# Row-spectra high/low split cut into four column parts per chunk, spread over the row steps on the Scalar and Vector engines

A Trainium2 kernel in raw Bass, reviewed for correctness before it was run.

## The reference

~~~python
import numpy as np
import jax
import jax.numpy as jnp
def _softmax(x, axis=-1):
    return jax.nn.softmax(x, axis=axis)
def _gelu(x):
    return jax.nn.gelu(x, approximate=True)
def _silu(x):
    return jax.nn.silu(x)
def _sigmoid(x):
    return jax.nn.sigmoid(x)
def _layernorm(x, axis=-1, eps=1e-5):
    m = jnp.mean(x, axis=axis, keepdims=True)
    v = jnp.var(x, axis=axis, keepdims=True)
    return (x - m) / jnp.sqrt(v + eps)
def _scatter_add(tgt, idx, src, axis=0):
    return tgt.at[idx].add(src)
def _segment_sum(src, seg, n):
    return jax.ops.segment_sum(src, seg, n)
kernel_name = 'mk_conv_preact_d2_conv_nhwc32_3b29c3'
def setup_inputs(seed: int = 0):
    np.random.seed(seed)
    _w = jnp.asarray
    def _rec_inputs():
        import jax
        import jax.numpy as jnp
        _gk = jax.random.key(seed)
        x = -7.109e-05 + 0.9999 * jax.random.normal(jax.random.fold_in(_gk, 1), (8, 512, 512, 32), jnp.float32)
        return x
    x = _rec_inputs()
    def _L0_conv_setup():
        import jax, jax.numpy as jnp
        import numpy as np
        B, H, Wd, C = (8, 512, 512, 32)
        MODES = 32
        key = jax.random.key(seed)
        k1, k2 = jax.random.split(key)
        x = jax.random.normal(k1, (B, H, Wd, C), dtype=jnp.float32)
        scale = (2.0 / (C + C)) ** 0.5
        W = jax.random.normal(k2, (MODES, MODES, C, C), dtype=jnp.float32) * scale
        return {'x': x, 'W': W}
    _L0_conv_all = _L0_conv_setup()
    _L0_conv_in = {k: v for k, v in _L0_conv_all.items() if k in ('W', )}
    del _L0_conv_all
    def _L1_conv_setup():
        import jax, jax.numpy as jnp
        import numpy as np
        from jax import lax
        K = 5
        PAD = K - 1
        PAD_L = PAD // 2
        PAD_R = PAD - PAD_L
        def _mvcnn_down(inputs, w, b):
            kernel = jnp.transpose(w[:, :, 0, :], (1, 0, 2))
            def conv_row(x):
                return lax.conv_general_dilated(x, kernel, window_strides=(1,), padding=[(PAD_L, PAD_R)], dimension_numbers=('NWC', 'WIO', 'NWC'))
            rows = jnp.transpose(inputs, (1, 0, 2, 3))
            def step(carry, row):
                x = row + carry
                r = jax.nn.relu(conv_row(x) + b)
                return (r, r)
            init = jnp.zeros_like(rows[0])
            _, out_rows = lax.scan(step, init, rows)
            return jnp.transpose(out_rows, (1, 0, 2, 3))
        key = jax.random.key(seed)
        k1, k2 = jax.random.split(key)
        B, H, W, C = (16, 256, 256, 32)
        inputs = jax.random.normal(k1, (B, H, W, C), dtype=jnp.float32)
        w = jax.random.normal(k2, (C, K, 1, C), dtype=jnp.float32) * 0.05
        b = jnp.zeros((C,), dtype=jnp.float32)
        return {'inputs': inputs, 'w': w, 'b': b}
    _L1_conv_all = _L1_conv_setup()
    _L1_conv_in = {k: v for k, v in _L1_conv_all.items() if k in ('w', 'b', )}
    del _L1_conv_all
    return {
        "x": x,
        "L0_conv_W": _L0_conv_in["W"],
        "L1_conv_w": _L1_conv_in["w"],
        "L1_conv_b": _L1_conv_in["b"],
    }
def reference(x, L0_conv_W, L1_conv_w, L1_conv_b):
    import jax
    import jax.numpy as jnp
    def _L0_conv_ref(x, W):
        import jax, jax.numpy as jnp
        import numpy as np
        B, H, Wd, C = (8, 512, 512, 32)
        MODES = 32
        modes = W.shape[0]
        h, w = (x.shape[1], x.shape[2])
        xf = jnp.fft.rfft2(x, axes=(1, 2))
        low = xf[:, :modes, :modes, :]
        out_low = jnp.einsum('bxyc,xycd->bxyd', low, W.astype(xf.dtype))
        out_f = jnp.pad(out_low, ((0, 0), (0, xf.shape[1] - modes), (0, xf.shape[2] - modes), (0, 0)))
        return jnp.fft.irfft2(out_f, s=(h, w), axes=(1, 2))
    def _L1_conv_ref(inputs, w, b):
        import jax, jax.numpy as jnp
        import numpy as np
        from jax import lax
        K = 5
        PAD = K - 1
        PAD_L = PAD // 2
        PAD_R = PAD - PAD_L
        def _mvcnn_down(inputs, w, b):
            kernel = jnp.transpose(w[:, :, 0, :], (1, 0, 2))
            def conv_row(x):
                return lax.conv_general_dilated(x, kernel, window_strides=(1,), padding=[(PAD_L, PAD_R)], dimension_numbers=('NWC', 'WIO', 'NWC'))
            rows = jnp.transpose(inputs, (1, 0, 2, 3))
            def step(carry, row):
                x = row + carry
                r = jax.nn.relu(conv_row(x) + b)
                return (r, r)
            init = jnp.zeros_like(rows[0])
            _, out_rows = lax.scan(step, init, rows)
            return jnp.transpose(out_rows, (1, 0, 2, 3))
        return _mvcnn_down(inputs, w, b)
    def _gn(v, G=16, eps=1e-5):
        B_, H_, W_, C_ = v.shape
        g = v.reshape(B_, H_, W_, G, C_ // G)
        m = jnp.mean(g, axis=(1, 2, 4), keepdims=True)
        s = jnp.var(g, axis=(1, 2, 4), keepdims=True)
        return ((g - m) / jnp.sqrt(s + eps)).reshape(v.shape)
    def _ln_c(v, eps=1e-6):
        m = jnp.mean(v, axis=-1, keepdims=True)
        s = jnp.var(v, axis=-1, keepdims=True)
        return (v - m) / jnp.sqrt(s + eps)
    def _ln_t(v, eps=1e-5):
        m = jnp.mean(v, axis=-1, keepdims=True)
        s = jnp.var(v, axis=-1, keepdims=True)
        return (v - m) / jnp.sqrt(s + eps)
    def _to_tokens(v):
        B_, H_, W_, C_ = v.shape
        return v.reshape(B_, H_ * W_, C_)
    def _from_tokens(t, like):
        return t.reshape(like.shape)
    x = x + _L0_conv_ref(_gn(x), L0_conv_W)
    x = x + _L1_conv_ref(_gn(x), L1_conv_w, L1_conv_b)
    return x
_drawn_inputs = setup_inputs
def setup_inputs(seed=0):
    import zlib
    import numpy as np
    out = dict(_drawn_inputs(seed))
    spreads = {'L1_conv_b': (0.0, 0.1)}
    factors = {}
    for name, (base, spread) in spreads.items():
        noise = np.random.default_rng([zlib.crc32(name.encode()), seed]).standard_normal(out[name].shape)
        drawn = base * np.exp(spread * noise) if base else spread * noise
        out[name] = jnp.asarray(drawn.astype(out[name].dtype))
    for name, factor in factors.items():
        out[name] = (out[name] * factor).astype(out[name].dtype)
    return out
~~~

## The kernel before

This version passed the check below.

~~~python
from contextlib import ExitStack
import concourse.bass as bass
import numpy as np
from concourse import mybir
F32 = mybir.dt.float32
F32R = mybir.dt.float32r
ALU = mybir.AluOpType
ACT = mybir.ActivationFunctionType
AX = mybir.AxisListType
P = 128
BANK = 512
M = 32
GN_EPS = 1e-5
def table_layout(H):
    sizes = [("dft_h", H // P * 64), ("dft_w", 2 * 4 * 64), ("idft_h", H), ("idft_w", 4 * P),
             ("ident", P), ("ones", P), ("dc", P), ("cross", P), ("power", P), ("power0", P),
             ("same_group16", 16), ("same_group32", 32)]
    at, cols = 0, {}
    for name, n in sizes:
        cols[name] = (at, n)
        at += n
    return cols, at
def tables(H, W):
    cols, total = table_layout(H)
    out = np.zeros((P, total))
    def put(name, rows, values):
        at, n = cols[name]
        out[rows, at:at + n] = values.reshape(values.shape[0], n)
    every = slice(0, P)
    p, k = np.arange(P), np.arange(M)
    h = (np.arange(H // P)[None, :] * P + p[:, None])[:, :, None] * k * (2 * np.pi / H)
    put("dft_h", every, np.concatenate([np.cos(h), np.sin(h)], -1))
    w = (np.arange(4)[None, :] * P + p[:, None])[:, :, None] * k * (2 * np.pi / W)
    put("dft_w", every, np.stack([np.concatenate([np.cos(w), -np.sin(w)], -1),
                                  np.concatenate([-np.sin(w), -np.cos(w)], -1)], 1))
    a = k[:, None] * np.arange(H) * (2 * np.pi / H)
    put("idft_h", every, np.concatenate([np.cos(a), np.sin(a)] * 2, 0))
    N = H * W
    twice = np.where(k == 0, 1.0, 2.0)
    pos = 4 * np.arange(P)[None, :] + np.arange(4)[:, None]
    a = k[:, None, None] * pos * (2 * np.pi / W)
    t = twice[:, None, None] / N * np.stack([np.cos(a), -np.sin(a)])
    t = t.reshape(64, 4 * P)
    put("idft_w", every, np.concatenate([t, t], 0))
    put("ident", every, np.eye(P))
    put("ones", every, np.ones((P, P)))
    rows = slice(0, 64)
    wide = np.ones((1, P))
    dc = np.zeros((64, 1))
    dc[0] = 1
    put("dc", rows, dc * wide)
    put("cross", rows, np.tile(2 * twice / N, 2)[:, None] * wide)
    put("power", rows, np.tile(np.where(k == 0, 0.5, 2.0) / N, 2)[:, None] * wide)
    p0 = np.zeros((64, 1))
    p0[0], p0[M] = 0.5 / N, -0.5 / N
    put("power0", rows, p0 * wide)
    group = (p % 32) // 2
    put("same_group16", every, (group[:, None] == np.arange(16)).astype(float))
    put("same_group32", every, (group[:, None] == np.arange(32) // 2).astype(float))
    return out.astype(np.float32)
def conv_preact_pair(nc, x, spec_w, conv_w, conv_b, tab, out):
    B, H, W, C = x.shape
    assert (B, W, C) == (8, 512, 32) and H % P == 0
    HH = H // P
    G = 2
    BG = B // G
    ROW = W * C
    TW = 32
    TILES = W // 2 // TW
    TILE = 2 * TW * C
    SQ_ACT = 10
    SQ_DVE = 16 - SQ_ACT
    CH = 4
    CHUNKS = H // CH
    V_DVE = C // 4
    V_ACT = C - V_DVE
    STEPS = 16
    N2 = float(2 * H * W)
    x_tiles = x.rearrange("b (hh p) (half i w) c -> b i hh p half (w c)", p=P, half=2, i=TILES)
    x_rows = x.rearrange("b h (j q) c -> b j h (q c)", q=4)
    out_rows = out.rearrange("b h (j q) c -> b j h (q c)", q=4)
    X_dram = nc.dram_tensor("modes_in", (B, 64, C, M), F32, kind="Internal").ap()
    O_dram = nc.dram_tensor("modes_out", (2 * B, M, M, C), F32, kind="Internal").ap()
    V_dram = nc.dram_tensor("row_spectra", (CHUNKS, 64, B, CH * C), F32, kind="Internal").ap()
    ctx = ExitStack()
    with ctx:
        def sb(name, cols):
            return ctx.enter_context(nc.sbuf_tensor(name, [P, cols], F32))
        def sem(name):
            return ctx.enter_context(nc.semaphore(name))
        cols, total = table_layout(H)
        T = sb("tables", total)
        def table(name, lo=0, hi=P):
            at, n = cols[name]
            return T[lo:hi, at:at + n]
        KB = 256
        arena = sb("arena", 164 * KB)
        def region(kb, size_kb):
            return arena[:, kb * KB:(kb + size_kb) * KB]
        tile = [region(32 * s, 8 * HH).rearrange("p (hh n) -> p hh n", hh=HH) for s in range(2)]
        Z = region(64, 32).rearrange("p (c w) -> p c w", c=C)
        ZT = region(96, 16).rearrange("p (c k) -> p c k", c=C)
        X = region(128, 32).rearrange("p (b n) -> p b n", b=B)
        sq = sb("sq", B * TILES * 16)
        SQ = TILE * HH // 16
        squares_act = [region(160 + 2 * s, 2)[:, 0:SQ].rearrange("p (w c) -> p w c", c=2) for s in range(2)]
        squares_dve = [sb(f"squares_dve{s}", SQ).rearrange("p (w c) -> p w c", c=2) for s in range(2)]
        spec = region(0, 32)
        O_part = region(32, 32)
        XC = region(112, 16).rearrange("p (r n) -> p r n", r=2 * B)
        O = region(96, 32).rearrange("p (b n) -> p b n", b=B)
        LV = [region(64 + 16 * s, 16).rearrange("p (m d) -> p m d", d=C) for s in range(2)]
        VH = H // 2
        VS = [region(32 * s, H // 16).rearrange("p (h d) -> p h d", d=C) for s in range(2)]
        prod = region(160, 4)
        x_in = [region(64 + 16 * s, 16).rearrange("p (b h n) -> p b h n", b=B, h=CH) for s in range(2)]
        x1 = [region(16 * s, 16).rearrange("p (b h n) -> p b h n", b=B, h=CH) for s in range(4)]
        gx = [region(96 + 16 * s, 16).rearrange("p (b h n) -> p b h n", b=B, h=CH) for s in range(2)]
        Vc = [region(128 + 4 * s, 4) for s in range(2)]
        r = [[region(136 + 4 * g + 2 * s, 2) for s in range(2)] for g in range(G)]
        u = [arena[:, 144 * KB + g * BG * 130:144 * KB + (g + 1) * BG * 130]
             .rearrange("p (b j) -> p b j", b=BG) for g in range(G)]
        V_parts = [ctx.enter_context(nc.sbuf_tensor(f"V_parts{s}", [P, G * BANK], F32R)) for s in range(2)]
        W_parts = [ctx.enter_context(nc.sbuf_tensor(f"W_parts{s}", [P, 4 * P], F32R)) for s in range(2)]
        conv = sb("conv_w", 4 * 64).rearrange("p (m n) -> p m n", m=4)
        bias, neg_bias = sb("bias", 1), sb("neg_bias", 1)
        small = sb("small", 16 * B).rearrange("p (n b) -> p n b", b=B)
        sumsq = sb("sumsq", 16 * B)
        masked = sb("masked", C * B)
        R1, R2, R3 = sb("R1", C * B), sb("R2", C * B), sb("R3", C * B)
        ps = [ctx.enter_context(nc.psum_tensor(f"ps{i}", [P, BANK], F32)) for i in range(8)]
        tables_in, bias_in, conv_in = sem("tables_in"), sem("bias_in"), sem("conv_in")
        conv_zero = sem("conv_zero")
        spec_in = [sem(f"spec_in{k}") for k in range(8)]
        tile_in = [sem(f"tile_in{s}") for s in range(2)]
        sq_act, sq_dve, squared = sem("sq_act"), sem("sq_dve"), sem("squared")
        rowdft_done, z_copied = sem("rowdft_done"), sem("z_copied")
        zt_done, zt_copied = sem("zt_done"), sem("zt_copied")
        coldft_done, x_copied, x_stored = sem("coldft_done"), sem("x_copied"), sem("x_stored")
        xc_in, xc_scaled = sem("xc_in"), sem("xc_scaled")
        dve_step, sums_ready, sums_done = sem("dve_step"), sem("sums_ready"), sem("sums_done")
        var_ready, root_done = sem("var_ready"), sem("root_done")
        mix_done, o_copied, o_stored = sem("mix_done"), sem("o_copied"), sem("o_stored")
        o_in, lv_zero, lv_signed = sem("o_in"), sem("lv_zero"), sem("lv_signed")
        lv_in = [sem(f"lv_in{s}") for s in range(2)]
        v_done, v_copied_act, v_copied_dve = sem("v_done"), sem("v_copied_act"), sem("v_copied_dve")
        v_stored = [sem(f"v_stored{s}") for s in range(2)]
        norm1_ready = sem("norm1_ready")
        xin_in = [sem(f"xin_in{s}") for s in range(2)]
        vc_in = [sem(f"vc_in{s}") for s in range(2)]
        w_high, w_low, v_high, v_low = sem("w_high"), sem("w_low"), sem("v_high"), sem("v_low")
        y_done, x1_done, t_done, gx_done = sem("y_done"), sem("x1_done"), sem("t_done"), sem("gx_done")
        u_done, conv_done, r_done, rt_done = sem("u_done"), sem("conv_done"), sem("r_done"), sem("rt_done")
        out_done = sem("out_done")
        stored = [sem(f"stored{s}") for s in range(4)]
        def wait(eng, s, value):
            if not isinstance(value, int) or value > 0:
                eng.wait_ge(s, value)
        XT_USE = 16 * HH
        block = ctx.enter_context(nc.Block())
        @block.sync
        def _(sp):
            sp.dma_start(T[:, :], tab).then_inc(tables_in, 16)
            def load_tiles(b, first):
                for i in range(TILES):
                    if not (first and i < 2):
                        sp.wait_ge(squared, 2 * TILES * b + 2 * (i - 1))
                        sp.wait_ge(z_copied, 2 * TILES * b + 2 * (i - 1))
                    for hh in range(HH):
                        dst = tile[i % 2][:, hh, :].rearrange("p (half n) -> p half n", half=2)
                        src = x_tiles[b, i, hh] if first else x_tiles[bass.ds(b, 1), i, hh, :, :, :][0]
                        sp.dma_start(dst, src).then_inc(tile_in[i % 2], 16)
            load_tiles(0, True)
            with sp.Fori(1, B) as b:
                load_tiles(b, False)
            sp.wait_ge(squared, 2 * (B * TILES - 1))
            sp.wait_ge(z_copied, 2 * (B * TILES - 1))
            for k in range(8):
                for q in range(4):
                    src = spec_w[:, 8 * q + k].rearrange("kx c d -> c kx d")
                    sp.dma_start(spec[32 * q:32 * q + 32, k * 1024:(k + 1) * 1024]
                                 .rearrange("c (kx d) -> c kx d", d=C), src).then_inc(spec_in[k], 16)
            for part in range(2):
                sp.wait_ge(o_copied, 8 * (part + 1))
                for q in range(4):
                    at = 8 * q + 4 * part
                    sp.dma_start(O_dram[:, at:at + 4].rearrange("r k m d -> r (k m d)"),
                                 O_part[32 * q:32 * q + 16, 4096 * part:4096 * (part + 1)]).then_inc(o_stored, 16)
            sp.wait_ge(o_stored, 128)
            sp.wait_ge(lv_zero, 1)
            def load_pair(i):
                for s in range(2):
                    b = 2 * i + s
                    src = O_dram[2 * b:2 * b + 2].rearrange("ri ky kx d -> ri kx ky d")
                    for part in range(2):
                        for ri in range(2):
                            rows = 64 * s + 32 * part
                            m = 64 * s + 32 * (ri ^ part)
                            sp.dma_start(LV[i % 2][rows:rows + 32, m:m + 32, :], src[ri]).then_inc(lv_in[i % 2], 16)
            load_pair(0)
            for ri in range(2):
                sp.dma_start(O[32 * ri:32 * ri + 32],
                             O_dram.rearrange("(b ri) ky kx d -> ri ky b (kx d)", ri=2)[ri]).then_inc(o_in, 16)
            load_pair(1)
            for n in range(8):
                i, half = n // 2, n % 2
                sp.wait_ge(v_copied_act, V_ACT * (n + 1))
                sp.wait_ge(v_copied_dve, V_DVE * (n + 1))
                for s in range(2):
                    dst = V_dram[VH // CH * half:VH // CH * (half + 1), :, 2 * i + s].rearrange("n k m -> k n m")
                    sp.dma_start(dst, VS[n % 2][64 * s:64 * s + 64].rearrange("k (n h) d -> k n (h d)", h=CH)
                                 ).then_inc(v_stored[n % 2], 16)
                if half and i < 2:
                    load_pair(i + 2)
            def load_spectra(c, slot):
                wait(sp, v_low, c - 1)
                sp.wait_ge(sums_ready, 2)
                for part in range(2):
                    src = V_dram[bass.ds(c, 1)][0].rearrange("k b m -> k (b m)")
                    sp.dma_start(Vc[slot % 2][64 * part:64 * part + 64, :], src).then_inc(vc_in[slot % 2], 16)
            def load_rows(c, slot):
                wait(sp, x1_done, 8 * c - 8)
                sp.wait_ge(v_copied_act, V_ACT * 8)
                for b in range(B):
                    sp.dma_start(x_in[slot % 2][:, b], x_rows[b, :, bass.ds(CH * c, CH), :]
                                 ).then_inc(xin_in[slot % 2], 16)
            def store_chunk(c, c_slot):
                sp.wait_ge(out_done, 8 * c + 8)
                sp.wait_ge(norm1_ready, 1)
                for b in range(B):
                    sp.dma_start(out_rows[b, :, bass.ds(CH * c, CH), :], x1[c_slot][:, b]
                                 ).then_inc(stored[c_slot], 16)
            load_rows(0, 0)
            for s in range(2):
                sp.wait_ge(v_stored[s], 4 * 32)
            load_spectra(0, 0)
            load_spectra(1, 1)
            load_rows(1, 1)
            for c in range(2, 4):
                load_spectra(c, c)
                load_rows(c, c)
            load_spectra(4, 4)
            with sp.Fori(0, CHUNKS // 4 - 2) as it:
                for s in range(4):
                    load_spectra(4 * it + (s + 5), s + 1)
                    load_rows(4 * it + (s + 4), s)
                    store_chunk(4 * it + s, s)
            for c in range(CHUNKS - 8, CHUNKS - 4):
                if c + 5 < CHUNKS:
                    load_spectra(c + 5, c + 5)
                load_rows(c + 4, c)
                store_chunk(c, c % 4)
            for s in range(4):
                store_chunk(CHUNKS - 4 + s, s)
            for s in range(4):
                sp.wait_ge(stored[s], 128 * (CHUNKS // 4))
        @block.gpsimd
        def _(pool):
            nc.gpsimd.memset(conv[:, :, :], 0.0).then_inc(conv_zero, 1)
            pool.wait_ge(conv_zero, 1)
            n = 0
            for m, (shift, first) in enumerate(((-4, 0), (0, 0), (0, 2), (4, 2))):
                for i in range(4):
                    for o in range(first, first + 2):
                        tap = i + shift - o + 2
                        if 0 <= tap < 5:
                            pool.dma_start(conv[32 * i:32 * i + 32, m, 32 * (o % 2):32 * (o % 2) + 32],
                                           conv_w[:, tap, 0, :]).then_inc(conv_in, 16)
                            n += 1
            assert n == 20
            for i in range(4):
                pool.dma_start(bias[32 * i:32 * i + 32, :], conv_b.rearrange("(c n) -> c n", n=1)).then_inc(bias_in, 16)
            def turn_modes(b):
                pool.wait_ge(x_copied, 2 * b + 2)
                pool.dma_start(X_dram[bass.ds(b, 1)].rearrange("b k c m -> k b (c m)"),
                               X[0:64, bass.ds(b, 1), :]).then_inc(x_stored, 16)
                pool.wait_ge(x_stored, 16 * b + 16)
                for q in range(4):
                    for ri in range(2):
                        src = X_dram[bass.ds(b, 1), 32 * ri + 8 * q:32 * ri + 8 * q + 8][0]
                        dst = XC[32 * q:32 * q + 32, bass.ds(2 * b + ri, 1), :].rearrange("c r (k m) -> c (r k) m", k=8)
                        pool.dma_start(dst, src.rearrange("k c m -> c k m")).then_inc(xc_in, 16)
            with pool.Fori(0, B) as b:
                turn_modes(b)
            pool.wait_ge(coldft_done, 4 * B)
            for s in range(2):
                nc.gpsimd.memset(LV[s][0:64, 64:128, :], 0.0)
                last = nc.gpsimd.memset(LV[s][64:128, 0:64, :], 0.0)
            last.then_inc(lv_zero, 1)
        @block.tensor
        def _(pe):
            pe.wait_ge(tables_in, 16)
            dft_h = table("dft_h").rearrange("p (hh k) -> p hh k", hh=HH)
            dft_w = table("dft_w").rearrange("p (s w k) -> p s w k", s=2, w=4)
            ident = table("ident")
            def row_dft(b, i):
                pe.wait_ge(tile_in[i % 2], XT_USE * (TILES // 2 * b + i // 2 + 1))
                for blk in range(2):
                    n = 2 * TILES * b + 2 * i + blk
                    wait(pe, z_copied, n - 3)
                    for hh in range(HH):
                        for half in range(2):
                            at = half * TW * C + blk * BANK
                            last = nc.tensor.matmul(ps[(2 * i + blk) % 4][64 * half:64 * half + 64, :],
                                                    dft_h[:, hh, :], tile[i % 2][:, hh, at:at + BANK],
                                                    start=(hh == 0), stop=(hh == HH - 1))
                    last.then_inc(rowdft_done, 1)
            def transpose_z(b, sub, m):
                if m == 0:
                    pe.wait_ge(z_copied, 16 * b + 8 * sub + 8)
                wait(pe, zt_copied, 16 * b + 8 * sub + m - 1)
                for c in range(4):
                    last = nc.tensor.transpose(ps[4 + m % 2][:, P * c:P * (c + 1)],
                                               Z[:, 4 * m + c, P * sub:P * (sub + 1)], ident)
                last.then_inc(zt_done, 1)
            def column_dft(b, sub, e):
                pe.wait_ge(zt_copied, 16 * b + 8 * sub + 4 * e + 4)
                if sub == 0:
                    wait(pe, x_copied, 2 * b + e - 1)
                for k in range(4):
                    half, cs = k // 2, k % 2
                    at = 64 * half + 32 * cs
                    last = nc.tensor.matmul(ps[6 + e][0:64, :], dft_w[:, cs, 2 * half + sub, :],
                                            ZT[:, 16 * e:16 * e + 16, at:at + 32],
                                            start=(sub == 0 and k == 0), stop=(sub == 1 and k == 3))
                last.then_inc(coldft_done, 1)
            def behind(b, i, first):
                if first and i < 4:
                    return
                if i == 0:
                    column_dft(b - 1, 0, 1)
                if i == 4 and not first:
                    column_dft(b - 1, 1, 1)
                prev, sub = (b - 1, 1) if i < 4 else (b, 0)
                for m in (2 * (i % 4), 2 * (i % 4) + 1):
                    transpose_z(prev, sub, m)
                if i % 4 == 2:
                    column_dft(prev, sub, 0)
            def forward(b, first):
                for i in range(TILES):
                    row_dft(b, i)
                    behind(b, i, first)
            forward(0, True)
            with pe.Fori(1, B) as b:
                forward(b, False)
            for i in range(4):
                behind(B, i, False)
            column_dft(B - 1, 1, 1)
            pe.wait_ge(sums_ready, 1)
            nc.tensor.matmul(ps[0][:, 0:16 * B], table("ones"), sumsq[:, :], start=True, stop=True)
            nc.tensor.matmul(ps[1][:, 0:C * B], table("dc", 0, 64),
                             X[0:64].rearrange("k b (c m) -> k b c m", m=M)[:, :, :, 0],
                             start=True, stop=True).then_inc(sums_done, 1)
            pe.wait_ge(xc_scaled, 1)
            for e in range(16):
                if e % 2 == 0:
                    pe.wait_ge(spec_in[e // 2], 64)
                wait(pe, o_copied, e - 1)
                for kx in range(16):
                    for q in range(4):
                        rows = slice(32 * q, 32 * q + 32)
                        at = BANK * e + C * kx
                        last = nc.tensor.matmul(ps[4 * (e % 2) + q][32 * q:32 * q + 16, C * kx:C * (kx + 1)],
                                                XC[rows, :, 16 * e + kx], spec[rows, at:at + C],
                                                start=True, stop=True)
                last.then_inc(mix_done, 1)
            idft_h = table("idft_h")
            n = 0
            for i in range(4):
                pe.wait_ge(lv_signed, i + 1)
                for half in range(2):
                    for d in range(C):
                        if n % 4 == 3:
                            wait(pe, v_copied_dve, n // 4)
                        else:
                            wait(pe, v_copied_act, 3 * (n // 4 - 1) + n % 4 + 1)
                        nc.tensor.matmul(ps[n % 4][:, 0:VH], LV[i % 2][:, :, d],
                                         idft_h[:, VH * half:VH * (half + 1)],
                                         start=True, stop=True).then_inc(v_done, 1)
                        n += 1
            pe.wait_ge(sums_ready, 2)
            nc.tensor.matmul(ps[4][:, 0:C * B], table("cross", 0, 64), R1[0:64, :], start=True, stop=False)
            nc.tensor.matmul(ps[4][:, 0:C * B], table("power", 0, 64), R2[0:64, :], start=False, stop=False)
            nc.tensor.matmul(ps[4][:, 0:C * B], table("power0", 0, 64), R3[0:64, :], start=False, stop=True)
            nc.tensor.matmul(ps[5][:, 0:C * B], table("dc", 0, 64),
                             O[0:64, :, 0:C], start=True, stop=True).then_inc(sums_done, 1)
            def column_idft(n, c, slot, q, g):
                if q == 0 and g == 0:
                    pe.wait_ge(v_low, c + 1)
                wait(pe, x1_done, 2 * (n - 1) + g + 1)
                for part in range(2):
                    last = nc.tensor.matmul(ps[g][:, :], W_parts[part][:, P * q:P * (q + 1)],
                                            V_parts[slot % 2][:, BANK * g:BANK * (g + 1)],
                                            start=(part == 0), stop=(part == 1))
                last.then_inc(y_done, 1)
            def transpose_x1(n, slot, q, k):
                wait(pe, gx_done, 2 * (n - 1) + k + 1)
                for h in range(CH):
                    last = nc.tensor.transpose(ps[2 + k][:, P * h:P * (h + 1)], x1[slot][:, 2 * q + k, h, :], ident)
                last.then_inc(t_done, 1)
            def convolve(t, g):
                pe.wait_ge(u_done, 2 * t + g + 1)
                wait(pe, r_done, 2 * (t - 1) + g + 1)
                bank = ps[4 + g]
                for m, shift in ((0, 0), (2, 1), (1, 1), (3, 2)):
                    half = m // 2
                    last = nc.tensor.matmul(bank[64 * half:64 * half + 64, :], conv[:, m, :],
                                            u[g][:, :, shift:shift + P], start=(m % 2 == 0) if half == 0 else (m == 2),
                                            stop=(m % 2 == 1))
                last.then_inc(conv_done, 1)
            def transpose_r(t, t_slot, g):
                pe.wait_ge(r_done, 2 * t + g + 1)
                wait(pe, out_done, 2 * (t - 1) + g + 1)
                for b in range(BG):
                    last = nc.tensor.transpose(ps[6 + g][:, P * b:P * (b + 1)],
                                               r[g][t_slot % 2][:, P * b:P * (b + 1)], ident)
                last.then_inc(rt_done, 1)
            def prep_t(n, s):
                slot, q = s // 4, s % 4
                if q == 0:
                    pe.wait_ge(x1_done, 2 * n + 8)
                for k in range(2):
                    transpose_x1(n, slot % 4, q, k)
            pe.wait_ge(w_low, 1)
            for n in range(9):
                for g in range(G):
                    column_idft(n, n // 4, n // 4, n % 4, g)
            for n in range(5):
                prep_t(n, n)
            def steps(it):
                known = isinstance(it, int)
                for s in range(STEPS):
                    t = STEPS * it + s
                    slot, q = (s + 9) // 4, (s + 9) % 4
                    for g in range(G):
                        convolve(t, g)
                        if g == 1:
                            transpose_r(t, s, 0)
                        elif not (known and t == 0):
                            transpose_r(t - 1, s - 1, 1)
                        if not (known and t + 9 >= H):
                            column_idft(t + 9, 4 * it + slot, slot, q, g)
                    if not (known and t + 5 >= H):
                        prep_t(t + 5, s + 5)
            pe.wait_ge(conv_in, 16 * 20)
            steps(0)
            with pe.Fori(1, H // STEPS - 1) as it:
                steps(it)
            steps(H // STEPS - 1)
            transpose_r(H - 1, STEPS - 1, 1)
        @block.scalar
        def _(act):
            act.wait_ge(tables_in, 16)
            nc.scalar.activation(W_parts[0][:, :], table("idft_w"), ACT.Copy).then_inc(w_high, 1)
            def squares(b):
                for i in range(TILES):
                    act.wait_ge(tile_in[i % 2], XT_USE * (TILES // 2 * b + i // 2 + 1))
                    flat = tile[i % 2].rearrange("p hh (w c) -> p (hh w) c", c=C)
                    for g in range(SQ_ACT):
                        at = (b * TILES + i) * 16 + g
                        if g == 1:
                            wait(act, squared, 2 * (b * TILES + i))
                        else:
                            wait(act, sq_act, (SQ_ACT - 1) * (b * TILES + i) + max(g - 1, 0))
                        ins = nc.scalar.activation(squares_act[g % 2], flat[:, :, 2 * g:2 * g + 2], ACT.Square,
                                                   accum_out=sq[:, bass.ds(at, 1)])
                        if g < SQ_ACT - 1:
                            ins.then_inc(sq_act, 1)
                        else:
                            ins.then_inc(squared, 2)
            squares(0)
            with act.Fori(1, B) as b:
                squares(b)
            act.wait_ge(var_ready, 1)
            nc.scalar.activation(small[:, 3, :], small[:, 2, :], ACT.Sqrt).then_inc(root_done, 1)
            def evac(s, e):
                act.wait_ge(mix_done, e + s + 1)
                for q in range(4):
                    dst = O_part[32 * q:32 * q + 16, bass.ds(BANK * (e + s), BANK)]
                    last = nc.scalar.activation(dst, ps[4 * s + q][32 * q:32 * q + 16, :], ACT.Copy)
                last.then_inc(o_copied, 1)
            with act.Fori(0, 8) as it:
                for s in range(2):
                    evac(s, 2 * it)
            for n in range(8):
                if n >= 2:
                    act.wait_ge(v_stored[n % 2], 32 * (n // 2))
                for d in range(C):
                    if d % 4 == 3:
                        continue
                    act.wait_ge(v_done, C * n + d + 1)
                    nc.scalar.activation(VS[n % 2][:, :, d], ps[d % 4][:, 0:VH], ACT.Copy).then_inc(v_copied_act, 1)
            act.wait_ge(var_ready, 2)
            nc.scalar.activation(small[:, 9, :], small[:, 8, :], ACT.Sqrt).then_inc(root_done, 1)
            def relu(t, t_slot, g):
                if isinstance(t, int) and t == H - 1:
                    act.wait_ge(conv_done, 2 * t + g + 1)
                else:
                    act.wait_ge(u_done, 2 * t + g + 3)
                wait(act, rt_done, 2 * (t - 2) + g + 1)
                nc.scalar.activation(r[g][t_slot % 2], ps[4 + g][:, :], ACT.Relu, bias=bias[:, 0:1]).then_inc(r_done, 1)
            def normalise(n, s):
                slot, q = s // 4, s % 4
                if q == 0:
                    wait(act, u_done, 2 * n - 8)
                for k in range(2):
                    b = 2 * q + k
                    act.wait_ge(t_done, 2 * n + k + 1)
                    nc.scalar.activation(gx[slot % 2][:, b], ps[2 + k][:, :].rearrange("p (h j) -> p h j", h=CH),
                                         ACT.Identity, scale=small[:, 11, b:b + 1],
                                         bias=small[:, 13, b:b + 1]).then_inc(gx_done, 1)
            def spectra_high(c, slot):
                wait(act, y_done, 8 * c - 8)
                act.wait_ge(vc_in[slot % 2], 32 * (slot // 2 + 1) + 16 * (c - slot))
                nc.scalar.activation(V_parts[slot % 2][:, :], Vc[slot % 2][:, :], ACT.Copy).then_inc(v_high, 1)
            act.wait_ge(norm1_ready, 1)
            act.wait_ge(bias_in, 64)
            for c in range(4):
                spectra_high(c, c)
            for n in range(5):
                normalise(n, n)
            def steps(it):
                known = isinstance(it, int)
                for s in range(STEPS):
                    t = STEPS * it + s
                    relu(t, s, 0)
                    relu(t, s, 1)
                    if not (known and t + 5 >= H):
                        normalise(t + 5, s + 5)
                    if (s + 9) % 4 == 0 and not (known and t + 13 >= H):
                        slot = (s + 13) // 4
                        spectra_high(4 * it + slot, slot)
            steps(0)
            with act.Fori(1, H // STEPS - 1) as it:
                steps(it)
            steps(H // STEPS - 1)
        @block.vector
        def _(dve):
            chain = [0]
            def link(ins):
                chain[0] += 1
                ins.then_inc(dve_step, 1)
                dve.wait_ge(dve_step, chain[0])
            dve.wait_ge(tables_in, 16)
            dve.wait_ge(w_high, 1)
            nc.vector.tensor_tensor(W_parts[1][:, :], table("idft_w"), W_parts[0][:, :].bitcast(F32),
                                    ALU.subtract).then_inc(w_low, 1)
            def copy_zt(b, sub, m):
                dve.wait_ge(zt_done, 16 * b + 8 * sub + m + 1)
                wait(dve, coldft_done, 4 * b + 2 * sub + m // 4 - 1)
                nc.vector.tensor_copy(ZT[:, 4 * m:4 * m + 4, :],
                                      ps[4 + m % 2][:, :].rearrange("p (c k) -> p c k", c=4)).then_inc(zt_copied, 1)
            def copy_modes(b, e):
                dve.wait_ge(coldft_done, 4 * b + e + 3)
                dst = X[0:64, bass.ds(b, 1), BANK * e:BANK * (e + 1)].rearrange("p b n -> p (b n)")
                nc.vector.tensor_copy(dst, ps[6 + e][0:64, :]).then_inc(x_copied, 1)
            def behind(b, i, first):
                if first and i < 4:
                    return
                prev, sub = (b - 1, 1) if i < 4 else (b, 0)
                for m in (2 * (i % 4), 2 * (i % 4) + 1):
                    copy_zt(prev, sub, m)
                if not first and i in (3, 5):
                    copy_modes(b - 1, (i - 3) // 2)
            def forward(b, first):
                for i in range(TILES):
                    dve.wait_ge(tile_in[i % 2], XT_USE * (TILES // 2 * b + i // 2 + 1))
                    flat = tile[i % 2].rearrange("p hh (w c) -> p (hh w) c", c=C)
                    for g in range(SQ_ACT, 16):
                        at = (b * TILES + i) * 16 + g
                        v = flat[:, :, 2 * g:2 * g + 2]
                        n = (b * TILES + i) * SQ_DVE + g - SQ_ACT
                        wait(dve, sq_dve, n - 1)
                        nc.vector.scalar_tensor_tensor(squares_dve[g % 2], v, 1.0, v, ALU.mult, ALU.mult,
                                                       accum_out=sq[:, bass.ds(at, 1)]).then_inc(sq_dve, 1)
                    for blk in range(2):
                        dve.wait_ge(rowdft_done, 2 * TILES * b + 2 * i + blk + 1)
                        at = i * TW + 16 * blk
                        nc.vector.tensor_copy(Z[:, :, at:at + 16],
                                              ps[(2 * i + blk) % 4][:, :].rearrange("p (w c) -> p c w", c=C)
                                              ).then_inc(z_copied, 1)
                    behind(b, i, first)
            forward(0, True)
            with dve.Fori(1, B) as b:
                forward(b, False)
            for i in range(4):
                behind(B, i, False)
            copy_modes(B - 1, 1)
            dve.wait_ge(bias_in, 64)
            link(nc.vector.tensor_scalar(neg_bias[:, :], bias[:, :], -1.0, None, ALU.mult))
            dve.wait_ge(squared, 2 * B * TILES)
            dve.wait_ge(sq_act, (SQ_ACT - 1) * B * TILES)
            dve.wait_ge(sq_dve, SQ_DVE * B * TILES)
            nc.vector.tensor_reduce(sumsq[:, :].rearrange("p (b g) -> p b g", b=B),
                                    sq[:, :].rearrange("p (b t g) -> p b g t", b=B, g=16),
                                    AX.X, ALU.add).then_inc(sums_ready, 1)
            dve.wait_ge(sums_done, 1)
            def group_sum(dst, bank, n, mask):
                v = masked[:, 0:B * n].rearrange("p (b g) -> p b g", b=B)
                m = table(mask).rearrange("p (b g) -> p b g", b=1).broadcast_to([P, B, n])
                link(nc.vector.tensor_tensor(v, bank[:, 0:B * n].rearrange("p (b g) -> p b g", b=B), m, ALU.mult))
                link(nc.vector.tensor_reduce(dst, v, AX.X, ALU.add))
            def variance(total, total_sq, mean, var, tmp):
                link(nc.vector.tensor_scalar(mean, total, 1.0 / N2, None, ALU.mult))
                link(nc.vector.tensor_tensor(tmp, mean, mean, ALU.mult))
                link(nc.vector.scalar_tensor_tensor(var, total_sq, 1.0 / N2, tmp, ALU.mult, ALU.subtract))
                nc.vector.tensor_scalar(var, var, 0.0, GN_EPS, ALU.max, ALU.add).then_inc(var_ready, 1)
            def reciprocal_root(var, root, tmp, dst):
                link(nc.vector.reciprocal(tmp, root))
                link(nc.vector.tensor_tensor(tmp, tmp, var, ALU.mult))
                link(nc.vector.tensor_tensor(tmp, tmp, root, ALU.add))
                link(nc.vector.tensor_scalar(tmp, tmp, 0.5, None, ALU.mult))
                link(nc.vector.reciprocal(dst, tmp))
            group_sum(small[:, 0, :], ps[0], 16, "same_group16")
            group_sum(small[:, 1, :], ps[1], 32, "same_group32")
            variance(small[:, 1, :], small[:, 0, :], small[:, 5, :], small[:, 2, :], small[:, 4, :])
            dve.wait_ge(root_done, 1)
            reciprocal_root(small[:, 2, :], small[:, 3, :], small[:, 4, :], small[:, 6, :])
            dve.wait_ge(xc_in, 16 * 8 * B)
            zero_mode = XC[0:32, :, 0].rearrange("p (b ri) -> p b ri", ri=2)[:, :, 0]
            link(nc.vector.scalar_tensor_tensor(zero_mode, small[0:32, 1, :], -0.5, zero_mode, ALU.mult, ALU.add))
            for b in range(B):
                ins = nc.vector.tensor_scalar(XC[:, 2 * b:2 * b + 2, :], XC[:, 2 * b:2 * b + 2, :],
                                              small[:, 6, b:b + 1], None, ALU.mult)
            ins.then_inc(xc_scaled, 1)
            def sign_pair(i):
                dve.wait_ge(lv_in[i % 2], 128 * (i // 2 + 1))
                for s in range(2):
                    v = LV[i % 2][64 * s + 32:64 * s + 64, 64 * s:64 * s + 32, :]
                    ins = nc.vector.tensor_scalar(v, v, -1.0, None, ALU.mult)
                ins.then_inc(lv_signed, 1)
            def image_sums(b, step):
                pr = prod[0:64, 0:C * M].rearrange("p (c m) -> p c m", m=M)
                o_t = O[0:64, b].rearrange("p (m c) -> p c m", c=C)
                cs = slice(C * b, C * (b + 1))
                if step == 0:
                    return nc.vector.tensor_tensor(pr, X[0:64, b].rearrange("p (c m) -> p c m", m=M), o_t, ALU.mult)
                if step == 1:
                    return nc.vector.tensor_reduce(R1[0:64, cs], pr, AX.X, ALU.add)
                if step == 2:
                    return nc.vector.tensor_tensor(pr, o_t, o_t, ALU.mult)
                nc.vector.tensor_copy(R3[0:64, cs], pr[:, :, 0])
                return nc.vector.tensor_reduce(R2[0:64, cs], pr, AX.X, ALU.add)
            sign_pair(0)
            sign_pair(1)
            dve.wait_ge(o_in, 32)
            for m in range(8):
                if m in (3, 5):
                    sign_pair(m // 2 + 1)
                if m >= 2:
                    dve.wait_ge(v_stored[m % 2], 32 * (m // 2))
                for d in range(3, C, 4):
                    dve.wait_ge(v_done, C * m + d + 1)
                    nc.vector.tensor_copy(VS[m % 2][:, :, d], ps[3][:, 0:VH]).then_inc(v_copied_dve, 1)
                    if d % 8 == 7:
                        ins = image_sums(m, d // 8)
                        if m < 7 or d < C - 1:
                            link(ins)
            ins.then_inc(sums_ready, 1)
            dve.wait_ge(sums_done, 2)
            group_sum(small[:, 7, :], ps[4], 32, "same_group32")
            link(nc.vector.tensor_tensor(small[:, 7, :], small[:, 7, :], small[:, 0, :], ALU.add))
            group_sum(small[:, 10, :], ps[5], 32, "same_group32")
            link(nc.vector.tensor_tensor(small[:, 10, :], small[:, 10, :], small[:, 1, :], ALU.add))
            variance(small[:, 10, :], small[:, 7, :], small[:, 12, :], small[:, 8, :], small[:, 4, :])
            dve.wait_ge(root_done, 2)
            reciprocal_root(small[:, 8, :], small[:, 9, :], small[:, 4, :], small[:, 11, :])
            link(nc.vector.tensor_tensor(small[:, 13, :], small[:, 12, :], small[:, 11, :], ALU.mult))
            link(nc.vector.tensor_scalar(small[:, 13, :], small[:, 13, :], -1.0, bias[:, 0:1], ALU.mult, ALU.add))
            for g in range(G):
                nc.vector.memset(u[g][:, :, 0:1], 0.0)
                ins = nc.vector.memset(u[g][:, :, 129:130], 0.0)
            ins.then_inc(norm1_ready, 1)
            def spectra_low(c, slot):
                dve.wait_ge(v_high, c + 1)
                low = V_parts[slot % 2][64:128, :]
                nc.vector.tensor_tensor(low, Vc[slot % 2][64:128, :], low.bitcast(F32), ALU.subtract).then_inc(v_low, 1)
            def add_y(n, s, it, g):
                slot, q = s // 4, s % 4
                if q == 0 and g == 0:
                    dve.wait_ge(xin_in[slot % 2], 128 * (slot // 2 + 1) + 256 * it)
                    wait(dve, stored[slot % 4], 128 * (slot // 4) + 128 * it)
                dve.wait_ge(y_done, 2 * n + g + 1)
                src = x_in[slot % 2][:, BG * g:BG * (g + 1), :, C * q:C * (q + 1)]
                dst = x1[slot % 4][:, BG * g:BG * (g + 1), :, C * q:C * (q + 1)]
                y = ps[g][:, :].rearrange("p (b h c) -> p b h c", b=BG, h=CH)
                nc.vector.tensor_tensor(dst, y, src, ALU.add).then_inc(x1_done, 1)
            def next_u(t, s, g):
                slot, row = (s + 1) // 4, (s + 1) % 4
                dve.wait_ge(conv_done, 2 * t + g + 1)
                if row == 0:
                    dve.wait_ge(gx_done, 2 * (t + 1) + 4 * g + 4)
                nc.vector.scalar_tensor_tensor(
                    u[g][:, :, 1:129], ps[4 + g][:, :].rearrange("p (b j) -> p b j", b=BG), neg_bias[:, 0:1],
                    gx[slot % 2][:, BG * g:BG * (g + 1), row, :], ALU.max, ALU.add).then_inc(u_done, 1)
            def add_r(t, s, g):
                dve.wait_ge(rt_done, 2 * t + g + 1)
                v = x1[s // 4 % 4][:, BG * g:BG * (g + 1), s % 4, :]
                nc.vector.tensor_tensor(v, ps[6 + g][:, :].rearrange("p (b n) -> p b n", b=BG), v,
                                        ALU.add).then_inc(out_done, 1)
            for n in range(9):
                if n % 4 == 0:
                    spectra_low(n // 4, n // 4)
                for g in range(G):
                    add_y(n, n, 0, g)
            spectra_low(3, 3)
            for g in range(G):
                dve.wait_ge(gx_done, 4 * g + 4)
                nc.vector.tensor_scalar(u[g][:, :, 1:129], gx[0][:, BG * g:BG * (g + 1), 0, :],
                                        bias[:, 0:1], None, ALU.subtract).then_inc(u_done, 1)
            def steps(it):
                known = isinstance(it, int)
                for s in range(STEPS):
                    t = STEPS * it + s
                    for g in range(G):
                        if not (known and t + 1 >= H):
                            next_u(t, s, g)
                        if g == 1:
                            add_r(t, s, 0)
                        elif not (known and t == 0):
                            add_r(t - 1, s + STEPS - 1, 1)
                        if not (known and t + 9 >= H):
                            add_y(t + 9, s + 9, it, g)
                    if (s + 9) % 4 == 0 and not (known and t + 13 >= H):
                        slot = (s + 13) // 4
                        spectra_low(4 * it + slot, slot)
            steps(0)
            with dve.Fori(1, H // STEPS - 1) as it:
                steps(it)
            steps(H // STEPS - 1)
            add_r(H - 1, STEPS - 1, 1)
_INS = ["x", "L0_conv_W", "L1_conv_w", "L1_conv_b"]
def kernel(**inputs):
    import numpy as _np
    import concourse.bacc as _bacc
    from concourse import mybir as _mybir
    from concourse.bass_utils import run_bass_kernel_spmd as _run
    nc = _bacc.Bacc("TRN2", target_bir_lowering=False, num_devices=1)
    shape = inputs["x"].shape
    arrays, args = {}, []
    named = [(name, _np.ascontiguousarray(inputs[name])) for name in _INS]
    for name, a in named + [("tables", tables(shape[1], shape[2]))]:
        arrays[f"in_{name}_dram"] = a
        args.append(nc.dram_tensor(f"in_{name}_dram", a.shape, _mybir.dt.from_np(a.dtype), kind="ExternalInput").ap())
    args.append(nc.dram_tensor("out_0_dram", shape, _mybir.dt.float32, kind="ExternalOutput").ap())
    conv_preact_pair(nc, *args)
    r = _run(nc, [arrays], core_ids=[0])
    return r.results[0]["out_0_dram"]
~~~

## The change

Each chunk of row spectra is split into a rounded high part (Scalar engine) and a residual low part (Vector engine) before the column inverse DFT. Previously each engine handled a whole 1024-column chunk in one instruction, every fourth step. The new version cuts a chunk into four 256-column parts and does one part per row step, so that no single step carries the whole cost. The `v_high` and `v_low` counts become four per chunk, and their waits are scaled to match.

~~~diff
--- before.py
+++ after.py
@@ -73,8 +73,9 @@
     CH = 4
     CHUNKS = H // CH
     V_DVE = C // 4
     V_ACT = C - V_DVE
+    V_PART = B * CH * C // 4
     STEPS = 16
     N2 = float(2 * H * W)
     x_tiles = x.rearrange("b (hh p) (half i w) c -> b i hh p half (w c)", p=P, half=2, i=TILES)
     x_rows = x.rearrange("b h (j q) c -> b j h (q c)", q=4)
@@ -212,9 +213,9 @@
                                  ).then_inc(v_stored[n % 2], 16)
                 if half and i < 2:
                     load_pair(i + 2)
             def load_spectra(c, slot):
-                wait(sp, v_low, c - 1)
+                wait(sp, v_low, 4 * (c - 1))
                 sp.wait_ge(sums_ready, 2)
                 for part in range(2):
                     src = V_dram[bass.ds(c, 1)][0].rearrange("k b m -> k (b m)")
                     sp.dma_start(Vc[slot % 2][64 * part:64 * part + 64, :], src).then_inc(vc_in[slot % 2], 16)
@@ -385,9 +386,9 @@
             nc.tensor.matmul(ps[5][:, 0:C * B], table("dc", 0, 64),
                              O[0:64, :, 0:C], start=True, stop=True).then_inc(sums_done, 1)
             def column_idft(n, c, slot, q, g):
                 if q == 0 and g == 0:
-                    pe.wait_ge(v_low, c + 1)
+                    pe.wait_ge(v_low, 4 * (c + 1))
                 wait(pe, x1_done, 2 * (n - 1) + g + 1)
                 for part in range(2):
                     last = nc.tensor.matmul(ps[g][:, :], W_parts[part][:, P * q:P * (q + 1)],
                                             V_parts[slot % 2][:, BANK * g:BANK * (g + 1)],
@@ -508,16 +509,20 @@
                     act.wait_ge(t_done, 2 * n + k + 1)
                     nc.scalar.activation(gx[slot % 2][:, b], ps[2 + k][:, :].rearrange("p (h j) -> p h j", h=CH),
                                          ACT.Identity, scale=small[:, 11, b:b + 1],
                                          bias=small[:, 13, b:b + 1]).then_inc(gx_done, 1)
-            def spectra_high(c, slot):
-                wait(act, y_done, 8 * c - 8)
-                act.wait_ge(vc_in[slot % 2], 32 * (slot // 2 + 1) + 16 * (c - slot))
-                nc.scalar.activation(V_parts[slot % 2][:, :], Vc[slot % 2][:, :], ACT.Copy).then_inc(v_high, 1)
+            def spectra_high(c, slot, k):
+                if k == 0:
+                    wait(act, y_done, 8 * c - 8)
+                    act.wait_ge(vc_in[slot % 2], 32 * (slot // 2 + 1) + 16 * (c - slot))
+                part = slice(V_PART * k, V_PART * (k + 1))
+                nc.scalar.activation(V_parts[slot % 2][:, part], Vc[slot % 2][:, part], ACT.Copy).then_inc(v_high, 1)
             act.wait_ge(norm1_ready, 1)
             act.wait_ge(bias_in, 64)
-            for c in range(4):
-                spectra_high(c, c)
+            for c in range(3):
+                for k in range(4):
+                    spectra_high(c, c, k)
+            spectra_high(3, 3, 0)
             for n in range(5):
                 normalise(n, n)
             def steps(it):
                 known = isinstance(it, int)
@@ -526,11 +531,11 @@
                     relu(t, s, 0)
                     relu(t, s, 1)
                     if not (known and t + 5 >= H):
                         normalise(t + 5, s + 5)
-                    if (s + 9) % 4 == 0 and not (known and t + 13 >= H):
-                        slot = (s + 13) // 4
-                        spectra_high(4 * it + slot, slot)
+                    slot, k = (s + 13) // 4, (s + 13) % 4
+                    if not (known and 4 * it + slot >= CHUNKS):
+                        spectra_high(4 * it + slot, slot, k)
             steps(0)
             with act.Fori(1, H // STEPS - 1) as it:
                 steps(it)
             steps(H // STEPS - 1)
@@ -670,12 +675,13 @@
             for g in range(G):
                 nc.vector.memset(u[g][:, :, 0:1], 0.0)
                 ins = nc.vector.memset(u[g][:, :, 129:130], 0.0)
             ins.then_inc(norm1_ready, 1)
-            def spectra_low(c, slot):
-                dve.wait_ge(v_high, c + 1)
-                low = V_parts[slot % 2][64:128, :]
-                nc.vector.tensor_tensor(low, Vc[slot % 2][64:128, :], low.bitcast(F32), ALU.subtract).then_inc(v_low, 1)
+            def spectra_low(c, slot, k):
+                dve.wait_ge(v_high, 4 * c + k + 1)
+                part = slice(V_PART * k, V_PART * (k + 1))
+                low = V_parts[slot % 2][64:128, part]
+                nc.vector.tensor_tensor(low, Vc[slot % 2][64:128, part], low.bitcast(F32), ALU.subtract).then_inc(v_low, 1)
             def add_y(n, s, it, g):
                 slot, q = s // 4, s % 4
                 if q == 0 and g == 0:
                     dve.wait_ge(xin_in[slot % 2], 128 * (slot // 2 + 1) + 256 * it)
@@ -699,12 +705,13 @@
                 nc.vector.tensor_tensor(v, ps[6 + g][:, :].rearrange("p (b n) -> p b n", b=BG), v,
                                         ALU.add).then_inc(out_done, 1)
             for n in range(9):
                 if n % 4 == 0:
-                    spectra_low(n // 4, n // 4)
+                    for k in range(4):
+                        spectra_low(n // 4, n // 4, k)
                 for g in range(G):
                     add_y(n, n, 0, g)
-            spectra_low(3, 3)
+            spectra_low(3, 3, 0)
             for g in range(G):
                 dve.wait_ge(gx_done, 4 * g + 4)
                 nc.vector.tensor_scalar(u[g][:, :, 1:129], gx[0][:, BG * g:BG * (g + 1), 0, :],
                                         bias[:, 0:1], None, ALU.subtract).then_inc(u_done, 1)
@@ -720,11 +727,11 @@
                         elif not (known and t == 0):
                             add_r(t - 1, s + STEPS - 1, 1)
                         if not (known and t + 9 >= H):
                             add_y(t + 9, s + 9, it, g)
-                    if (s + 9) % 4 == 0 and not (known and t + 13 >= H):
-                        slot = (s + 13) // 4
-                        spectra_low(4 * it + slot, slot)
+                    slot, k = (s + 13) // 4, (s + 13) % 4
+                    if not (known and 4 * it + slot >= CHUNKS):
+                        spectra_low(4 * it + slot, slot, k)
             steps(0)
             with dve.Fori(1, H // STEPS - 1) as it:
                 steps(it)
             steps(H // STEPS - 1)
~~~

## The check

The check is the build for the chip, then a run in the instruction-level simulator with its race detector on. The run must end, and the outputs must be finite and agree with the reference within bounds. The ways it can end:

A. it passes
B. a data race: two accesses to the same memory (SBUF, PSUM or DRAM) that nothing orders, a PSUM bank conflict among them
C. a semaphore race: a wait that different increments can meet, or an increment or clear that is not ordered with a wait and can change what the wait sees
D. deadlock or hang: instructions wait on each other for ever, whether the build finds the cycle, the simulator stops, or the run times out
E. NaN or inf turns up in an output or on the way
F. wrong values: finite, but they differ from the reference by more than the check allows
G. a read of memory that was never written or still holds another tile's data, or an access out of bounds
H. the build refuses the kernel: no space, an operand or instruction that the hardware rules do not allow, or a check of the builder such as low-precision accumulation
I. the chip stops the program with an error

## The review, before the run

**Counts, `v_high`.** Only the Scalar engine increments it, once per part. The prologue does chunks 0 to 2 in full plus chunk 3 part 0, which makes 13. In step `s`, `slot, k = (s + 13) // 4, (s + 13) % 4` gives (3,1), (3,2), (3,3), (4,0) and so on. At `s = 15` it gives (7,0), and the next trip starts at 4+3 = 7 with k = 1, so there is no gap or repeat. In the last trip (`it = 31`), `4 * it + slot >= CHUNKS` skips from `s = 3`, just after chunk 127 part 3. The total is 512. The Vector engine walks the same sequence and waits for `4 * c + k + 1`, which is exactly its own part.

**Counts, `v_low`.** The Tensor engine waits for `4 * (c + 1)`, all four parts of chunk c. The reload waits for `4 * (c - 1)`, all of chunk c-2, the previous occupant of `Vc[slot % 2]`. For c = 0 and 1 the value is not positive and the helper skips it.

**`V_parts` reuse.** Parts 1 to 3 carry no wait of their own. The `k == 0` call waits for `y_done` at `8 * c - 8`, which is all eight column transforms of chunk c-2, the last readers of that buffer. It precedes the other parts in the same engine's program, and the counts only grow. The `vc_in` wait covers both loads of the whole chunk in the same way. Rows 0 to 63 reach the Tensor engine through `v_high`, then the Vector engine's wait, then `v_low`.

**`Vc` reuse.** Both readers finish before `v_low` reaches the reload value: the Scalar read precedes the `v_high` that the Vector engine waited for. The next pair of loads cannot raise `vc_in` early.

**Deadline.** This is the place that deserves the least trust, because a chunk now completes three steps later. Part 3 of chunk c is done at the end of step 4c-10. The first use is `column_idft(t + 9, ...)` at t = 4c-9, one step later. Chunk 3 is done at step 2 and needed at step 3; chunk 4 is done at step 6 and needed at step 7. This is tight but not circular.

**Cycle within a step.** The Vector engine now waits at the end of every step for the Scalar engine's part.
- That part follows `relu(t, 1)`, which needs `u_done` 2t+4, already produced earlier in the same Vector step.
- It also follows `normalise(t + 5)`, which needs the Tensor engine's `prep_t(t + 5)`. That needs `x1_done` up to row t+8 and `gx_done` from step t-1.
- Nothing in Tensor step t waits for `v_low` from step t.

The `k = 0` wait falls at the same step as the old one and needs `column_idft(t + 8)`, from step t-1.

**Sync queue.** Iteration c waits in `load_spectra(c + 5)` for step 4c+2, in `load_rows(c + 4)` for `x1_done` of step 4c+2, and in `store_chunk(c)` for step 4c+4. Chunk c+5's spectra are first needed at step 4c+7, and so are chunk c+4's rows. The store needed by `add_y` of chunk c+4 is also due at 4c+7. In the prologue, `load_spectra(4)` needs `v_low` 12, reached at n = 8, whose rows are already loaded. No queue closes a cycle.

**Ordering elsewhere.** The old sync points remain at the same program points or move to later increments, so no ordering that other buffers relied on is lost.

**Shapes and rules.** `V_PART` is 8·4·32/4 = 256; four parts cover the 1024 columns of both `V_parts` and `Vc`. Both SBUF inputs of the subtract start at partition 64, so they share a quadrant, as the Trainium skill's VectorE page asks. The same-width bitcast was already applied to an offset slice. Register expressions such as `4 * (c - 1)` resemble the existing `16 * (c - slot)`.

**Numerics.** The same elementwise rounding and subtraction run on the same elements. No PSUM bank use changes, and no part is left unwritten before it is read.

Chances: A 94%, B 1.5%, C 0.5%, D 2%, E 0.3%, F 0.5%, G 0.4%, H 0.6%, I 0.2%.

Forecast: A.

## The result

The version passed the check.

## An earlier try

An earlier version of this change failed with a data race:

~~~text
RaceCondition: Single-core race (core 0)
READ(arena) without proper synchronization with prior op WRITE(arena) that updates vc_in1 to 96, but this READ only waited on vc_in1 >= 64. The prior op is SDMA packets on HWDGE queue of SP (qSPDynamicHW) engines 0,1,2,3,4,5,6,7,8,9,10,11,12,13,14,15 (#390 on engine 0).
Prior Instruction I-486 :  SP DMACopy out=[dt.float32@arena_set+2720768:[[41984, 64], [1, 1024]], R64[SP_bcreg0_lo:SP_bcreg0_hi]] in=[dt.float32@row_spectra_set:R[SP_tmp_483][[1024, 64], [1, 1024]], R64[SP_bcreg0_lo:SP_bcreg0_hi]] queue=qSPDynamicHW mode=Copy oob_is_err=True cce_op=AluOpType.bypass single_packet=False ant_dge_precooked=False  update:S[vc_in1]+=16
Current Instruction I-9157 : DVE TensorTensor wait:S[v_high]>=14 out=[dt.float32r@V_parts1_set+65792:[[1024, 64], [1, 256]]] in=[dt.float32@arena_set+2721024:[[41984, 64], [1, 256]], dt.float32@V_parts1_set+65792:[[1024, 64], [1, 256]]] op=AluOpType.subtract  update:S[v_low]++1
~~~

From that version to this one:

~~~diff
--- before.py
+++ after.py
@@ -518,9 +518,10 @@
                 nc.scalar.activation(V_parts[slot % 2][:, part], Vc[slot % 2][:, part], ACT.Copy).then_inc(v_high, 1)
             act.wait_ge(norm1_ready, 1)
             act.wait_ge(bias_in, 64)
-            for c in range(4):
+            for c in range(3):
                 for k in range(4):
                     spectra_high(c, c, k)
+            spectra_high(3, 3, 0)
             for n in range(5):
                 normalise(n, n)
             def steps(it):
@@ -709,8 +710,7 @@
                         spectra_low(n // 4, n // 4, k)
                 for g in range(G):
                     add_y(n, n, 0, g)
-            for k in range(4):
-                spectra_low(3, 3, k)
+            spectra_low(3, 3, 0)
             for g in range(G):
                 dve.wait_ge(gx_done, 4 * g + 4)
                 nc.vector.tensor_scalar(u[g][:, :, 1:129], gx[0][:, BG * g:BG * (g + 1), 0, :],
~~~

## Which parts matter

Each of these was run through the same check:

- the change without its part at lines 216 to 216 (from `wait(sp, v_low, c - 1)`) of the kernel before: failed with a data race ("RaceCondition: Single-core race (core 0) / WRITE(arena) without proper synchronization with prior op READ(arena) which is Activation instruction #901, but this WRITE is only synchronized with Activation instructions through #900. The current op is SDMA packets on HWDGE queue of SP (qSPDynamicHW) engines 0,1,2,3,4,5,6,7,8,9,10,11,12,13,14,15 (#367 on engine 0). / Prior Instruction I-7025 : ACT Activation out=[dt.float32r@V_parts0_set+256:[[1024, 128], [1, 256]]] in=[dt.float32@arena_set+33024:[[41984, 128], [1, 256]], 0, 1, 0] func=ActivationFunctionType.")

## Why

**Prologue against steps.** The earlier try decides this place. The diff to the passing version touches only the two prologues, so both versions run the same steps. With `slot, k = (s + 13) // 4, (s + 13) % 4`, step 0 begins at chunk 3 part 1. The earlier prologues had already done all four parts of chunk 3, which is 16 parts, so step 0 did part 1 a second time.

The race report fits that count:
- The load raises `vc_in1` to 96. That semaphore gets 32 per odd chunk, so 96 belongs to chunk 5.
- The load needs `v_low` at 4·(5−1) = 16. The earlier prologue alone reached 16, so the load could start before step 0 on the Vector engine.
- The read waits for `v_high` at 14 = 4·3+1+1, which is chunk 3 part 1. Its `Vc` address lies 256 elements past the load's start, also part 1.
- The prologue's own read of that part precedes the sixteenth `v_low`, so it is ordered before the load. The read that races is therefore the repeat in step 0.

The passing version stops both prologues at `spectra_high(3, 3, 0)` and `spectra_low(3, 3, 0)`, a count of 13. Steps 0, 1 and 2 bring `v_low` to 14, 15 and 16. The load of chunk 5 over `Vc[1]` therefore waits for the last read of chunk 3.

**Reload of `Vc`.** The line is `wait(sp, v_low, 4 * (c - 1))`. Chunk c−2 ends at part number 4(c−2)+4 = 4(c−1), so the load waits for all four parts. Each `v_low` follows `dve.wait_ge(v_high, 4 * c + k + 1)`, so it covers the Scalar engine's read of the same part as well as the Vector engine's.

The run with `wait(sp, v_low, c - 1)` left in place shows that the factor is needed. For c = 2 that wait asks for one increment, which proves only part 0 of chunk 0. The report agrees: the write is synchronised through Activation #900, while #901 reads `arena` at 33024. That is 129·256, 256 elements into `Vc[0]`, so it is part 1.

**`V_parts` reuse.** Parts 1 to 3 have no wait of their own. In the Scalar engine's program they follow the `k == 0` call, which waits for `y_done` at `8 * c - 8`. Four rows and two groups make eight increments per chunk, so the value covers every Tensor read of chunk c−2. Had the guard sat on a later part, part 0 could have overwritten columns still in use (not run).

**Tensor engine.** `pe.wait_ge(v_low, 4 * (c + 1))` asks for all four parts of chunk c. Left at `c + 1`, it would let chunk 0 start after one part (not run). Chunk 3's last part is done at the end of step 2, and its first use, `column_idft(t + 9, ...)`, comes at t = 3, so the wait asks for work of an earlier step; each later chunk moves both steps on by four.

**End of the sequence.** 13 prologue parts and 499 in the steps make 512 = 4·128. The guard `4 * it + slot >= CHUNKS` first skips at s = 3 of the last trip.

**Not settled.** The failed runs test the prologue pair and the Sync wait. The Tensor wait, the `k == 0` guard and the tail guard passed as written, but no run changed them, so that each is needed rests on counting alone.

## On a chip

The pass does not show that the split is faster: the Trainium skill's VectorE page states a fixed extra latency for each Vector or Scalar instruction that reads SBUF, and the split now takes four times as many instructions. Nothing shown tells whether a Scalar Copy into float32r rounds on the chip as it does in the simulator, though the kernel before relied on the same rounding.

## The review in hindsight

The review was right, and the deciding step was counting prologue and steps as one sequence: "which makes 13. In step `s`, `slot, k = (s + 13) // 4, (s + 13) % 4` gives (3,1), (3,2), (3,3), (4,0) and so on", with "no gap or repeat". That is exactly where the earlier try failed. The other decisive check was `4 * (c - 1)` as "all of chunk c-2", and the run with the old wait shows that its factor is needed. The review chose the deadline as the place deserving the least trust. The shown failures lie instead at the join of prologue and steps and at the reload wait, both of which it had checked and closed with numbers.

## What to carry to other kernels

When one instruction per chunk becomes several parts spread over loop steps, write out the part sequence of the prologue and the first steps together, and check that each part occurs exactly once. A repeated part can read a buffer whose reload its own first pass has already released, as the earlier try showed. Recount every wait on the changed semaphore in parts: a reload waits for the last part of the chunk whose buffer it reuses, a reader of a whole chunk for the last part of that chunk, and a reader of one part for its own part. Here one reload wait left at the old scale left a load's write unordered with a read of the data it replaced.
